# A change to a kernel

A Trainium2 kernel in raw Bass. Each change is traced through the code before it is run; then its result is given, and at the end why.

## The inputs

The reference program's inputs, by name, type and shape:

~~~text
x: float32 [2, 1024, 256]
ctx_1024: float32 [2, 77, 256]
L0_attn_g1: float32 [256]
L0_attn_Wq: float32 [1024, 256]
L0_attn_Wkv: float32 [128, 256]
L0_attn_Wout: float32 [256, 1024]
L0_attn_g2: float32 [256]
L0_xattn_W_q: float32 [256, 256]
L0_xattn_b_q: float32 [256]
L0_xattn_W_k: float32 [256, 256]
L0_xattn_b_k: float32 [256]
L0_xattn_W_v: float32 [256, 256]
L0_xattn_b_v: float32 [256]
L0_xattn_W_out: float32 [256, 256]
L0_xattn_b_out: float32 [256]
L0_ffn_w_router: float32 [256, 4]
L0_ffn_w_v: float32 [4, 256, 2048]
L0_ffn_w_proj: float32 [4, 1024, 256]
~~~

## The kernel

This version passes the check below. Parts that the changes do not touch are left out, as marked.

~~~python
import itertools
from contextlib import ExitStack
import concourse.bass as bass
from concourse import mybir
F32 = mybir.dt.float32
F32R = mybir.dt.float32r
I32 = mybir.dt.int32
ACT = mybir.ActivationFunctionType
ALU = mybir.AluOpType
AX = mybir.AxisListType
P = 128
BATCH, SEQ, DIM = 2, 1024, 256
TOKENS = BATCH * SEQ
TILES = TOKENS // P
TPB = SEQ // P
CH = DIM // P
HEADS, DH = 16, 64
GROUPS = 4
HPG = HEADS // GROUPS
QKV = HEADS * DH + 2 * DH
NQ = 3
QB = QKV // NQ
QH = (HEADS + 2) // 2
CTX, CPAD = 77, 80
XH, XD = 16, 16
HK = XH * CPAD
HKC = HK // P
HALF = HKC // CH
SB = 4 * CTX
EXP, HID = 4, 1024
SORTED = TOKENS // P + EXP - 1
ROW = DIM + 1
EPS = 1e-5
SIM_SCALE = 16.0
MASKED = -64.0
RING = 4
KV = TPB + 2
XS = 5
WB = 3
STAGES = [
    ("heads_out", 3, -1, 1), ("probs_turn", 0, -3, 1), ("q_norm", 0, 1, 2), ("probs_turn", 1, -3, 2),
    ("z2_turn", 0, -2, 3), ("q_norm", 1, 1, 3), ("out_turn", 0, -1, 5.5), ("probs_turn", 2, -3, 4),
    ("out_turn", 1, -1, 6.5), ("xq", 0, -2, 6), ("k_double", 0, 1, 4), ("v_parts", 0, 1, 5), ("q_turn", 0, 1, 7), ("q_low", 0, 1, 8),
    ("q_turn", 1, 1, 11), ("q_low", 1, 1, 12), ("q_turn", 2, 1, 14), ("q_low", 2, 1, 15),
    ("probs_v", 0, -3, 7), ("out_proj", 0, -1, 10), ("norm_x", 0, 2, 7), ("heads_out", 0, 0, 9),
    ("scores", 0, -2, 10), ("z_turn", 0, 2, 11), ("xa_norm", 0, -1, 13),
    ("scores", 1, -2, 12), ("xo_turn", 0, -3, 14), ("scores", 2, -2, 15),
    ("x1_stats", 0, -1, 16), ("probs_exp", 0, -2, 15), ("heads_out", 1, 0, 17),
    ("scores", 3, -2, 18), ("z2_norm", 0, -1, 20), ("qkv", 0, 2, 19), ("probs_exp", 1, -2, 19),
    ("xattn_out", 0, -3, 20), ("qkv", 1, 2, 21), ("probs_sum", 0, -2, 21),
    ("qkv_squares", 0, 2, 22), ("qkv", 2, 2, 23), ("probs_sum", 1, -2, 22), ("x2_norm", 0, -3, 23),
    ("qkv_squares", 1, 2, 24), ("logits", 0, -3, 24), ("heads_out", 2, 0, 25), ("logits", 1, -3, 26),
    ("qkv_sums", 0, 2, 26), ("logits", 2, -3, 27), ("qkv_sums", 1, 2, 28), ("logits", 3, -3, 29),
]
STAGES = [(name, part, shift, (at + 0.01 * n) / 33) for n, (name, part, shift, at) in enumerate(STAGES)]
X_PARTS = [(0, 2), (2, TPB), (TPB, TILES)]
ONCE = [("kv", 0, -2, 6, 0), ("kv", 1, -2, 6, 0), ("kv", 2, -2, 7, 0), ("kv", 3, -2, 7, 0),
        ("stats", 1, -2, 7, 0), ("blocks", 0, -1, 7, 0), ("stats", 2, 3, 3, 0), ("blocks", 0, 4, 3, 1)]
ONCE += [("v_turn", n, slot, 5 + n, b) for b, slot in ((0, 0), (1, 5)) for n in range(3)]
READER = {
    "kv": ["dve"] * 4, "z_turn": ["act"], "qkv": ["act"] * 3, "q_turn": ["dve"] * 3,
    "heads_out": ["dve"] * 4, "out_turn": ["act"] * 2, "out_proj": ["dve"], "z2_turn": ["act"],
    "xq": ["act"], "scores": ["dve"] * 4, "probs_turn": ["act"] * 3, "probs_v": ["dve"], "xo_turn": ["act"],
    "xattn_out": ["dve"], "v_turn": ["act"] * 3,
}
LN = 4
AHEAD = 3
LATER = {"pe": 0, "dve": 2, "act": 3, "pool": 3}
AT_THE_END = {"xattn_out": 0.61, "x2_norm": 0.70, "logits": 0.72}
UNITS = 2 * EXP * CH
EARLY = [("weights_high", 0, TILES - 1, 24), ("weights_low", 0, TILES - 1, 27)]
EARLY += [("weights_high", 1, TILES, 0), ("weights_low", 1, TILES, 1), ("weights_high", 2, TILES, 1), ("weights_low", 2, TILES, 2),
          ("weights_high", 3, TILES, 4), ("weights_low", 3, TILES, 5), ("weights_high", 4, TILES, 6), ("weights_low", 4, TILES, 7)]
EARLY += [("weights_high", 5, TILES + 1, 1), ("weights_low", 5, TILES + 1, 2), ("weights_high", 6, TILES + 1, 3),
          ("weights_low", 6, TILES + 1, 4), ("weights_high", 7, TILES + 1, 5), ("weights_low", 7, TILES + 1, 6)]
EARLY += [("weights_high", 8, TILES + 2, 0), ("weights_low", 8, TILES + 2, 0), ("weights_high", 9, TILES + 2, 2),
          ("weights_low", 9, TILES + 2, 3)]
EARLY_UNITS = 10
RAW = 4
IDLE_POSITIONS = 8
MIN_POSITIONS = 8
FIRST_SLOT, LAST_SLOT = -2, TILES - 1 + 3
def plan_steps():
    steps, start = [], []
    for t in range(TILES):
        for g in range(GROUPS):
            start.append(len(steps))
            steps += [(t, g, j) for j in range(t % TPB + 1)]
    start.append(len(steps))
    return steps, start
def lows_early(here):
    owed = []
    for stages in here:
        n = 0
        while n < len(stages):
            name, part, t = stages[n]
            if name in READER:
                for entry in owed:
                    entry[1] += 1
                for key, _ in [entry for entry in owed if entry[1] >= WB]:
                    for later in here:
                        if key in later:
                            later.remove(key)
                    n = stages.index((name, part, t))
                    stages.insert(n, key)
                    n += 1
                owed = [entry for entry in owed if entry[1] < WB]
                if name == "q_turn":
                    owed.append([("q_low", part, t), 0])
            elif name == "q_low":
                owed = [entry for entry in owed if entry[0] != (name, part, t)]
            n += 1
def plan_side(start, freed):
    positions, side = [], []
    counts = {e: sum(1 for q, _ in freed if q == e) for e in ("act", "dve")}
    turned = {}
    def fill(name, part, t):
        if name == "q_low":
            counts["dve"] += 1
            freed[turned[part, t]] = ("dve", counts["dve"])
        if name not in READER:
            return None
        if name == "q_turn":
            turned[part, t] = len(freed)
            freed.append(None)
            return len(freed) - 1
        e = READER[name][part]
        counts[e] += 1
        freed.append((e, counts[e]))
        return len(freed) - 1
    for slot in range(FIRST_SLOT, LAST_SLOT + 1):
        if 0 <= slot < TILES:
            own = range(start[GROUPS * slot], start[GROUPS * (slot + 1)])
            ks = []
            most = len(own) - AHEAD
            for n, k in enumerate(own[:most]):
                ks += [k] + [None] * (max(most, MIN_POSITIONS - AHEAD) * (n + 1) // most - len(ks) - 1)
            ks += own[most:]
        else:
            ks = [None] * IDLE_POSITIONS
        here = [[] for _ in ks]
        placed = []
        for name, part, shift, at in STAGES:
            n = int(at * len(ks))
            if name == "heads_out" and shift == 0 and 0 <= slot < TILES:
                n = max(n, ks.index(start[GROUPS * slot + part + 1] - 1) + 2)
                n = min(n, len(ks) - 1)
            if slot > TILES and name in AT_THE_END:
                at = AT_THE_END[name]
                n = int(at * len(ks))
            if name == "heads_out" and part == 3:
                n = 1
            if name == "out_turn":
                n = max(n, 1)
            placed.append((n, at, name, part, slot + shift))
        for n, at, name, part, t in sorted(placed):
            if not 0 <= t < TILES:
                continue
            here[n].append((name, part, t))
        for name, n, its_slot, at in EARLY:
            if slot == its_slot:
                here[at].append((name, n, TILES))
        for name, n, its_slot, at, b in ONCE:
            if slot == its_slot:
                here[at].append((name, n, b))
        if slot == -1:
            ks += [None] * max(LATER.values())
            here += [[] for _ in range(max(LATER.values()))]
        lows_early(here)
        positions += ks
        side += [[(name, part, t, fill(name, part, t)) for name, part, t in stages] for stages in here]
    return positions, side
def build(nc, x, wqkv_t, wout_t, g1, g2, ctx_t, xwq_t, xwk_t, xwv_t, xwout_t, biases, xbout,
          wr_t, w_v, w_proj, out):
    steps, group_start = plan_steps()
    N_STEPS = len(steps)
    freed = []
    positions, side = plan_side(group_start, freed)
    group_end = {group_start[n + 1] - 1: n for n in range(len(group_start) - 1)}
    job_of = {(name, part, t): job for here in side for name, part, t, job in here}
    N_SIDE = len(freed)
    x_rows = x.rearrange("(t p) d -> p t d", p=P)
    with ExitStack() as keep:
        def sem(name):
            return keep.enter_context(nc.semaphore(name))
        def sb(ctx, name, shape, dt=F32):
            return ctx.enter_context(nc.sbuf_tensor(name, shape, dt))
# ... lines 188 to 191 left out
        xall = sb(keep, "xall", [P, TILES, ROW])
        ident = sb(keep, "ident", [P, P])
        half = sb(keep, "half", [P, HEADS + 2])
        logits = sb(keep, "logits", [P, TILES, EXP])
# ... lines 196 to 200 left out
        early = ExitStack()
# ... lines 202 to 247 left out
        xa = sb(early, "xa", [P, DIM])
        xc = sb(early, "xc", [P, DIM])
        z2 = sb(early, "z2", [P, DIM])
        z3 = sb(early, "z3", [P, DIM])
        junk = sb(early, "junk", [P, DIM])
        wrb = sb(early, "wrb", [P, EXP, DIM])
        g2b = sb(early, "g2b", [P, DIM])
        boutb = sb(early, "boutb", [P, DIM])
        st2 = sb(early, "st2", [P, 6])
        mv2 = sb(early, "mv2", [P, LN, 2])
        ri2 = sb(early, "ri2", [P, LN, 1])
        rs2 = sb(early, "rs2", [P, LN, 1])
        rl = sb(early, "rl", [P, HPG])
        mx = sb(early, "mx", [P, XH])
        sm = sb(early, "sm", [P, XH])
# ... lines 263 to 289 left out
        end = sb(late, "end", [P, EXP + 1])
# ... lines 291 to 297 left out
        S = [keep.enter_context(nc.psum_tensor(f"S{n}", [P, 512], F32)) for n in range(AHEAD)]
        O = [keep.enter_context(nc.psum_tensor(f"O{n}", [P, 512], F32)) for n in range(2)]
        W = [keep.enter_context(nc.psum_tensor(f"W{n}", [P, 512], F32)) for n in range(WB)]
        HT = [W[2], S[2]]
        sorted_rows = nc.dram_tensor("sorted_rows", [SORTED * P, ROW], F32, kind="Internal").ap()
# ... lines 303 to 335 left out
        pv_done = sem("pv_done")
        ot_ready = sem("ot_ready")
        rl_ready = sem("rl_ready")
        ln_step = sem("ln_step")
        ln_root = sem("ln_root")
        qn_ready = sem("qn_ready")
        ln_self = sem("ln_self")
        xa_ready = sem("xa_ready")
        x1_ready = sem("x1_ready")
        xa_step = sem("xa_step")
        z2_ready = sem("z2_ready")
# ... lines 347 to 353 left out
        z3_ready = sem("z3_ready")
# ... lines 355 to 384 left out
        def halves_of(part):
            return [(slice(DH * n, DH * (n + 1)), slice(8 * part + n, 8 * part + 8, 2)) for n in range(2)]
        def freed_wait(eng, job):
            if job >= WB:
                who, n = freed[job - WB]
                eng.wait_ge(act_freed if who == "act" else dve_freed, n)
        def store(pool, n):
            pool.wait_ge(res_ready, n + 1)
            pool.indirect_dma_start(out=out, out_offset=bass.IndirectOffsetOnAxis(
                ap=xs[:, n % XS, DIM:ROW].bitcast(I32), axis=0), in_=res[:, n % 2, :], in_offset=None,
                bounds_check=TOKENS - 1, oob_is_err=False).then_inc(stored[n % 2], 16)
        def program(engine):
            for n in range(len(positions) + LATER[engine]):
                k = positions[n] if n < len(positions) else None
                m = n - LATER[engine]
                yield k, side[m] if m >= 0 else []
        def on_diagonal(k):
            return steps[k][2] == steps[k][0] % TPB
        def freed_count(name, part, t):
            return freed[job_of[name, part, t]][1]
        def job_count(name, part, t):
            return job_of[name, part, t] + 1
        @block.sync
        def _(sp):
            def load_x(n):
                lo, hi = X_PARTS[n]
                sp.dma_start(xall[:, lo:hi, 0:DIM], x_rows[:, lo:hi, :]).then_inc(x_in[n], 16)
            load_x(0)
            sp.dma_start(wk[:], xwk_t.rearrange("(c p) n -> p c n", p=P)).then_inc(kv_in, 16)
            sp.dma_start(wv[:], xwv_t.rearrange("(c p) n -> p c n", p=P)).then_inc(kv_in, 16)
            sp.dma_start(ctxs[:], ctx_t.rearrange("(c p) n -> p c n", p=P)).then_inc(kv_in, 16)
            sp.dma_start(bcol[:], biases).then_inc(kv_in, 16)
            load_x(1)
            sp.dma_start(wq2[:], xwq_t.rearrange("(c p) n -> p c n", p=P)).then_inc(wk_in, 16)
            sp.dma_start(wo2[:], xwout_t.rearrange("(c p) n -> p c n", p=P)).then_inc(wk_in, 16)
            sp.dma_start(wout[:], wout_t.rearrange("(c p) n -> p c n", p=P)).then_inc(wo_in, 16)
            sp.dma_start(g2b[:], g2.rearrange("(a n) -> a n", a=1).broadcast_to([P, DIM])).then_inc(rows_in, 16)
            sp.dma_start(boutb[:], xbout.rearrange("(a n) -> a n", a=1).broadcast_to([P, DIM])).then_inc(rows_in, 16)
            sp.dma_start(wrb[:], wr_t.rearrange("(a e) n -> a e n", a=1).broadcast_to([P, EXP, DIM])).then_inc(rows_in, 16)
            load_x(2)
            sp.wait_ge(x_in[2], 16)
            sp.wait_ge(consts, 12)
            for n in range(SORTED):
                sp.dma_start(sorted_rows[n * P:(n + 1) * P, :], pad_row[:]).then_inc(pad_out, 16)
            def load_raw(n):
                e, c, a = n // (2 * CH), n // 2 % CH, n % 2
                if n >= RAW:
                    sp.wait_ge(wlo_ready, n - RAW + 1)
                sp.dma_start(raw[:, n % RAW, :], w_v[e, c * P:(c + 1) * P, a * HID:(a + 1) * HID])\
                    .then_inc(raw_in[n % RAW], 16)
            sp.wait_ge(bd_ready, 2 * CH * BATCH)
            sp.wait_ge(side_ready, job_count("v_turn", 2, 1))
            for n in range(RAW):
                load_raw(n)
            sp.wait_ge(side_ready, job_count("q_turn", 2, TILES - 1))
            sp.wait_ge(v_ready, 2 * TILES)
            for e in range(EXP):
                sp.dma_start(wps[:, e], w_proj[e].rearrange("(c p) n -> p c n", p=P)).then_inc(ffn_w, 16)
            for n in range(RAW, UNITS):
                load_raw(n)
            sp.wait_ge(scattered, 16 * TILES)
            for n in range(SORTED):
                if n >= XS:
                    sp.wait_ge(stored[(n - XS) % 2], 16 * ((n - XS) // 2 + 1))
                sp.dma_start(xs[:, n % XS, :], sorted_rows[n * P:(n + 1) * P, :]).then_inc(xs_in[n % XS], 16)
        @block.gpsimd
        def _(pool):
            nc.gpsimd.memset(ident[:], 0.0).then_inc(consts, 1)
            nc.gpsimd.memset(tri[:], 1.0).then_inc(consts, 1)
            nc.gpsimd.memset(below[:], MASKED).then_inc(consts, 1)
            nc.gpsimd.memset(own[:], 1.0).then_inc(consts, 1)
            nc.gpsimd.memset(half[:], -0.5).then_inc(consts, 1)
            nc.gpsimd.memset(ones[:], 1.0).then_inc(consts, 1)
            nc.gpsimd.memset(pad_row[:], 0.0).then_inc(consts, 1)
            pool.wait_ge(consts, 7)
            nc.gpsimd.affine_select(out=ident[:], in_=ident[:], compare_op=ALU.not_equal, fill=1.0, base=0,
# ... lines 461 to 475 left out
            def roots_of_x(n):
                lo, hi = X_PARTS[n]
                pool.wait_ge(stats_in, n + 1)
                nc.gpsimd.tensor_tensor(rstd[:, lo:hi], rin[:, lo:hi], half[:, 0:hi - lo], ALU.pow).then_inc(rstd_ok, 1)
            roots_of_x(0)
            n_root = 0
            def root():
                nonlocal n_root
                n_root += 1
                pool.wait_ge(ln_step, n_root)
                nc.gpsimd.tensor_tensor(rs2[:, n_root % LN, :], ri2[:, n_root % LN, :], half[:, 0:1], ALU.pow).then_inc(ln_root, 1)
            for k, stages in program("pool"):
                for name, part, t, job in stages:
                    if name == "stats":
                        roots_of_x(part)
                    elif name == "qkv_sums" and part == 1:
# ... lines 492 to 494 left out
                        nc.gpsimd.tensor_tensor(rn[:, 0:HEADS + 1], ssc[:, 0:HEADS + 1], half[:, 0:HEADS + 1],
                                                ALU.pow).then_inc(rn_ready, 1)
                    elif name == "v_parts":
                        pool.wait_ge(qn_ready, 2 * t + 2)
                        if t >= KV:
                            pool.wait_ge(pv_done, group_start[GROUPS * TPB * ((t - KV) // TPB + 1)])
                        vs = t % KV
                        nc.gpsimd.tensor_copy(vhi[:, vs, 0:DH], qn[:, HEADS + 1, :]).then_inc(v_ready, 1)
                        pool.wait_ge(v_ready, 2 * t + 1)
                        nc.gpsimd.tensor_tensor(vlo[:, vs, 0:DH], qn[:, HEADS + 1, :], vhi[:, vs, 0:DH].bitcast(F32),
                                                ALU.subtract).then_inc(v_ready, 1)
                    elif name == "out_proj":
                        root()
                    elif name == "xa_norm":
                        pool.wait_ge(rows_in, 48)
                        pool.wait_ge(xa_ready, t + 1)
                        nc.gpsimd.tensor_tensor(xa[:], xa[:], g2b[:], ALU.mult).then_inc(xa_step, 1)
                        pool.wait_ge(xa_step, t + 1)
                        nc.gpsimd.tensor_tensor(xall[:, t, 0:DIM], xall[:, t, 0:DIM], xa[:], ALU.add)\
                            .then_inc(x1_ready, 1)
                    elif name == "x1_stats":
                        root()
                    elif name == "z2_norm":
                        pool.wait_ge(z2_ready, t + 1)
                        nc.gpsimd.tensor_tensor(xall[:, t, 0:DIM], xall[:, t, 0:DIM], boutb[:], ALU.add)\
                            .then_inc(x1b_ready, 1)
                    elif name == "xattn_out":
                        root()
            pool.wait_ge(pad_out, 16 * SORTED)
            pool.wait_ge(x2_ready, TILES)
            pool.wait_ge(logit_ready, TILES)
            nc.gpsimd.iota(tnum_i[:], pattern=[[1, SORTED + 1]], base=0, channel_multiplier=0).then_inc(tile_num, 1)
            pool.wait_ge(pos_ready, 1)
            for t in range(TILES):
                pool.indirect_dma_start(out=sorted_rows, out_offset=bass.IndirectOffsetOnAxis(ap=pos_i[:, t:t + 1], axis=0),
                                        in_=xall[:, t, :], in_offset=None).then_inc(scattered, 16)
            for n in range(SORTED):
                pool.wait_ge(f_step, n + 1)
                nc.gpsimd.tensor_tensor(frs[:], fri[:], half[:, 0:1], ALU.pow).then_inc(f_root, 1)
                if n >= 3:
                    store(pool, n - 3)
# ... lines 536 to 541 left out
        def _(act):
            def carry_off(G_):
                act.wait_ge(pv_done, group_start[G_ + 1])
                if G_ >= 2:
                    act.wait_ge(rl_ready, G_ - 1)
                nc.scalar.copy(oT[0:DH + 1, G_ % 2, :], O[G_ % 2][0:DH + 1, :]).then_inc(ot_ready, 1)
            def weights_high(n):
                if n == 0:
                    act.wait_ge(side_ready, job_count("qkv", NQ - 1, TILES - 1))
                elif n < 8:
                    act.wait_ge(pv_done, N_STEPS)
                elif n < 11:
                    act.wait_ge(side_ready, job_count("out_proj", 0, TILES - 1))
                elif n < 13:
                    act.wait_ge(side_ready, job_count("scores", 3, TILES - 1))
                act.wait_ge(raw_in[n % RAW], 16 * (n // RAW + 1))
                nc.scalar.copy(whl[:, n, 0, :], raw[:, n % RAW, :]).then_inc(whi_ready, 1)
            act.dma_start(g1c[:], g1).then_inc(w_in, 16)
            act.dma_start(wqkv[:], wqkv_t.rearrange("(c p) n -> p c n", p=P)).then_inc(w_in, 16)
            for n, (k, stages) in enumerate(program("act")):
# ... lines 562 to 572 left out
                for name, part, t, job in stages:
# ... lines 574 to 637 left out
                    elif name == "probs_turn":
# ... lines 639 to 642 left out
                        nc.scalar.copy(pT[:, 4 * part:4 * part + c, :].rearrange("p c q -> p (c q)"),
                                       W[job % WB][:, 0:c * P]).then_inc(act_freed, 1)
            act.wait_ge(act_freed, max(n for e, n in freed if e == "act"))
            act.wait_ge(pe_ready, 2 * TILES)
            act.wait_ge(qth_ready, 5 * TILES)
# ... lines 648 to 653 left out
            def rows_high(n):
                act.wait_ge(f_turn, n + 1)
                if n >= 1:
                    act.wait_ge(up_ready, 2 * n)
                nc.scalar.copy(fzh[:].rearrange("p c n -> p (c n)"), W[0][:, 0:DIM]).then_inc(fzh_ready, 1)
            def hidden_out(n):
                for c in range(2):
                    act.wait_ge(h_turned, 2 * n + c + 1)
                    if n >= 2 and c == 0:
                        act.wait_ge(down_ready, n - 1)
                    nc.scalar.copy(hT[n % 2][:, 4 * c:4 * c + 4, :].rearrange("p c q -> p (c q)"), HT[c][:]).then_inc(hT_ready, 1)
# ... lines 665 to 675 left out
            hidden_out(SORTED - 1)
        @block.vector
        def _(dve):
            n_ln = 0
            n_used = 0
            n_self = 0
            def own_step(ins):
                nonlocal n_self
                n_self += 1
                ins.then_inc(ln_self, 1)
                dve.wait_ge(ln_self, n_self)
            def root_of(src):
                nonlocal n_ln
                n_ln += 1
                n = n_ln % LN
                own_step(nc.vector.bn_stats(st2[:], src))
                own_step(nc.vector.bn_aggr(mv2[:, n, :], st2[:]))
                if n_ln > LN:
                    dve.wait_ge(ln_root, n_ln - LN)
                nc.vector.tensor_scalar(ri2[:, n, :], mv2[:, n, 1:2], EPS, None, ALU.add).then_inc(ln_step, 1)
            def normed(out_, src):
                nonlocal n_used
                n_used += 1
                dve.wait_ge(ln_root, n_used)
                return nc.vector.tensor_scalar(out_, src, mv2[:, n_used % LN, 0:1], rs2[:, n_used % LN, :],
                                               ALU.subtract, ALU.mult)
            def weights_low(n):
                dve.wait_ge(whi_ready, n + 1)
                nc.vector.tensor_tensor(whl[:, n, 1, :], raw[:, n % RAW, :], whl[:, n, 0, :].bitcast(F32),
                                        ALU.subtract).then_inc(wlo_ready, 1)
# ... lines 706 to 711 left out
            def statistics(n):
                lo, hi = X_PARTS[n]
                dve.wait_ge(x_in[n], 16)
                for t in range(lo, hi):
                    nc.vector.bn_stats(stat[:, t, :], xall[:, t, 0:DIM]).then_inc(stats_ok, 1)
                for t in range(lo, hi):
                    dve.wait_ge(stats_ok, t + lo + 1)
                    nc.vector.bn_aggr(mv[:, t, :], stat[:, t, :]).then_inc(stats_ok, 1)
                dve.wait_ge(stats_ok, 2 * hi)
                nc.vector.tensor_scalar(rin[:, lo:hi], mv[:, lo:hi, 1], 1.0 + EPS, EPS * EPS, ALU.mult, ALU.add)\
                    .then_inc(stats_in, 1)
            def blocks(b):
                for m in range(CH):
                    for dst, src in ((kbd, m), (vbd, CH + m)):
                        nc.vector.tensor_tensor(dst[:, b, m], own[:], kvT[:, src, b, :].unsqueeze(1).broadcast_to([P, 8, CPAD]),
                                                ALU.mult).then_inc(bd_ready, 1)
# ... lines 728 to 736 left out
            for k, stages in program("dve"):
# ... lines 738 to 744 left out
                for name, part, t, job in stages:
# ... lines 746 to 788 left out
                    elif name == "q_low":
                        bank = W[job_of["q_turn", part, t] % WB]
                        if part < 2:
                            for n, (rows, heads) in enumerate(halves_of(part)):
                                other = slice(DH, P) if n == 0 else slice(0, DH)
                                dve.wait_ge(qth_ready, 5 * t + 2 * part + n + 1)
                                low = nc.vector.tensor_tensor(qT[t % 2][other, heads, :],
                                                              bank[rows, :].rearrange("p (h q) -> p h q", q=P),
                                                              qT[t % 2][rows, heads, :].bitcast(F32), ALU.subtract)
                                low.then_inc(dve_freed if n else qtl_ready, 1)
                        else:
                            dve.wait_ge(qth_ready, 5 * t + 5)
                            nc.vector.tensor_tensor(kT[:, t % KV, 1, :], bank[:, 0:P], kT[:, t % KV, 0, :].bitcast(F32),
                                                    ALU.subtract).then_inc(dve_freed, 1)
                    elif name == "heads_out":
                        dve.wait_ge(side_ready, job + 1)
                        src = W[job % WB][:, 0:HPG * (DH + 1)].rearrange("p (h d) -> p h d", d=DH + 1)
                        if part > 0 or t > 0:
                            dve.wait_ge(dve_freed, freed_count("heads_out", (part - 1) % GROUPS, t if part else t - 1))
                        nc.vector.reciprocal(rl[:], src[:, :, DH]).then_inc(rl_ready, 1)
                        dve.wait_ge(rl_ready, GROUPS * t + part + 1)
                        if t >= 2 and part == 0:
                            dve.wait_ge(side_ready, job_count("out_turn", 1, t - 2))
                        nc.vector.tensor_tensor(
                            on[t % 2][:, part * DIM:(part + 1) * DIM].rearrange("p (h d) -> p h d", d=DH),
                            src[:, :, 0:DH], rl[:].unsqueeze(2).broadcast_to([P, HPG, DH]), ALU.mult)\
                            .then_inc(dve_freed, 1)
                    elif name == "out_proj":
                        dve.wait_ge(side_ready, job + 1)
                        if t >= 1:
                            dve.wait_ge(xa_ready, t)
                        nc.vector.tensor_copy(xc[:], W[job % WB][:, 0:DIM]).then_inc(dve_freed, 1)
                        dve.wait_ge(dve_freed, freed[job][1])
                        root_of(xc[:])
                    elif name == "xa_norm":
                        if t >= 1:
                            dve.wait_ge(x1_ready, t)
                        normed(xa[:], xc[:]).then_inc(xa_ready, 1)
                    elif name == "x1_stats":
                        dve.wait_ge(x1_ready, t + 1)
                        root_of(xall[:, t, 0:DIM])
                    elif name == "z2_norm":
                        if t >= 1:
                            dve.wait_ge(side_ready, job_count("z2_turn", 0, t - 1))
                        normed(z2[:], xall[:, t, 0:DIM]).then_inc(z2_ready, 1)
                    elif name == "scores":
                        dve.wait_ge(side_ready, job + 1)
                        if t >= 1 and part == 0:
                            dve.wait_ge(side_ready, job_count("probs_turn", 2, t - 1))
                        src = W[job % WB][:, 0:SB].rearrange("p (h k) -> p h k", k=CTX)
                        nc.vector.tensor_reduce(mx[:, 4 * part:4 * part + 4], src, AX.X, ALU.max).then_inc(mx_ready, 1)
                        dve.wait_ge(mx_ready, 4 * t + part + 1)
                        nc.vector.tensor_tensor(sc[:, 4 * part:4 * part + 4, 0:CTX], src,
# ... lines 842 to 854 left out
                    elif name == "probs_v":
                        dve.wait_ge(side_ready, job + 1)
                        dve.wait_ge(rsm_ready, t + 1)
                        if t >= 1:
                            dve.wait_ge(side_ready, job_count("xo_turn", 0, t - 1))
                        nc.vector.tensor_tensor(xo[:].rearrange("p (h d) -> p h d", d=XD),
                                                W[job % WB][:, 0:DIM].rearrange("p (h d) -> p h d", d=XD),
                                                rsm[:].unsqueeze(2).broadcast_to([P, XH, XD]), ALU.mult)\
                            .then_inc(dve_freed, 1)
                    elif name == "xattn_out":
# ... lines 865 to 867 left out
                            .then_inc(dve_freed, 1)
                        dve.wait_ge(dve_freed, freed[job][1])
                        dve.sem_inc(x2_ready, 1)
                        root_of(xall[:, t, 0:DIM])
                    elif name == "weights_low":
                        weights_low(part)
                    elif name == "x2_norm":
                        normed(z3[:], xall[:, t, 0:DIM]).then_inc(z3_ready, 1)
                    elif name == "logits":
                        dve.wait_ge(rows_in, 48)
                        dve.wait_ge(z3_ready, t + 1)
                        own_step(nc.vector.tensor_tensor_reduce(junk[:], z3[:], wrb[:, part, :], 1.0, 0.0, ALU.mult, ALU.add,
                                                                logits[:, t, part:part + 1]))
# ... lines 881 to 883 left out
            def r(ins):
                nonlocal n_r
                n_r += 1
                ins.then_inc(route, 1)
                dve.wait_ge(route, n_r)
# ... lines 889 to 932 left out
            def f(ins):
                nonlocal n_f
                n_f += 1
                ins.then_inc(f_self, 1)
                dve.wait_ge(f_self, n_f)
            for n in range(EARLY_UNITS, UNITS):
                weights_low(n)
            def norm_rows(n):
                src = xs[:, n % XS, 0:DIM]
                dve.wait_ge(xs_in[n % XS], 16 * (n // XS + 1))
                f(nc.vector.bn_stats(fst[:], src))
                f(nc.vector.bn_aggr(fmv[:], fst[:]))
                nc.vector.tensor_scalar(fri[:], fmv[:, 1:2], EPS, None, ALU.add).then_inc(f_step, 1)
                dve.wait_ge(f_root, n + 1)
                if n >= 1:
                    dve.wait_ge(f_turn, n)
                nc.vector.tensor_scalar(fz[:], src, fmv[:, 0:1], frs[:], ALU.subtract, ALU.mult).then_inc(fz_ready, 1)
            def rows_low(n):
                dve.wait_ge(fzh_ready, n + 1)
                nc.vector.tensor_tensor(fzl[:].rearrange("p c n -> p (c n)"), W[0][:, 0:DIM],
                                        fzh[:].rearrange("p c n -> p (c n)").bitcast(F32), ALU.subtract)\
                    .then_inc(fzT_ready, 1)
            def add_rows(n):
                dve.wait_ge(down_ready, n + 1)
                if n >= 2:
                    dve.wait_ge(stored[n % 2], 16 * (n // 2))
                nc.vector.tensor_tensor(res[:, n % 2, :], xs[:, n % XS, 0:DIM], W[1][:, 0:DIM], ALU.add)\
                    .then_inc(res_ready, 1)
# ... lines 961 to 977 left out
        def _(pe):
# ... lines 979 to 995 left out
            def values_of(k):
                t, g, j = steps[k]
                G_ = GROUPS * t + g
# ... lines 999 to 1146 left out
            def turn_rows(n):
                pe.wait_ge(fz_ready, n + 1)
                if n >= 1:
                    pe.wait_ge(fzT_ready, n)
                for c in range(CH):
                    mm = nc.tensor.transpose(W[0][:, c * P:(c + 1) * P], fz[:, c * P:(c + 1) * P], ident[:])
                mm.then_inc(f_turn, 1)
# ... lines 1154 to 1168 left out
            def turn_hidden(n):
                pe.wait_ge(h_ready, 2 * n + 2)
                for q in range(2):
                    if n >= 1:
                        pe.wait_ge(hT_ready, 2 * (n - 1) + q + 1)
                    for c in range(4):
                        mm = nc.tensor.transpose(HT[q][:, c * P:(c + 1) * P],
                                                 gate[:, n % 2, (4 * q + c) * P:(4 * q + c + 1) * P], ident[:])
                    mm.then_inc(h_turned, 1)
            def down(n, expert):
                if n >= 1:
                    pe.wait_ge(res_ready, n)
                flat = wps[:].rearrange("p e c n -> p (e c n)")
                for c in range(HID // P):
                    if c % 4 == 0:
                        pe.wait_ge(hT_ready, 2 * n + c // 4 + 1)
                    at = expert * (HID // P * DIM) + c * DIM
                    mm = nc.tensor.matmul(W[1][:, 0:DIM], hT[n % 2][:, c, :], flat[:, bass.ds(at, DIM)],
                                          start=c == 0, stop=c == HID // P - 1)
                mm.then_inc(down_ready, 1)
# ... lines 1189 to 1201 left out
ONEHOT_STEPS = 10
ROUTE_STEPS = 34
def kernel(**inputs):
# ... lines 1205 to 1228 left out
    for name, a in arrays.items():
        a = np.ascontiguousarray(a)
        feed[f"in_{name}"] = a
        args[name] = nc.dram_tensor(f"in_{name}", a.shape, mybir.dt.from_np(a.dtype), kind="ExternalInput").ap()
    out = nc.dram_tensor("out_0", (TOKENS, DIM), F32, kind="ExternalOutput").ap()
# ... lines 1234 to 1237 left out
~~~

## The check

Each version is built for the chip and then run in the instruction-level simulator with its race detector on. The run must end, and the outputs must be finite and agree with the reference within bounds. A version can fail by a data race, a semaphore race, a deadlock, NaN or inf, wrong values, a read of memory that it has not written, or a refusal by the build. The simulator fills memory that was never written with NaN and refuses most reads of bytes that still belong to an earlier tile.

## Change 1, to the kernel above

~~~diff
--- before.py
+++ after.py
@@ -38,21 +38,41 @@
 XS = 5
 WB = 3
 STAGES = [
-    ("heads_out", 3, -1, 1), ("probs_turn", 0, -3, 1), ("q_norm", 0, 1, 2), ("probs_turn", 1, -3, 2),
-    ("z2_turn", 0, -2, 3), ("q_norm", 1, 1, 3), ("out_turn", 0, -1, 5.5), ("probs_turn", 2, -3, 4),
-    ("out_turn", 1, -1, 6.5), ("xq", 0, -2, 6), ("k_double", 0, 1, 4), ("v_parts", 0, 1, 5), ("q_turn", 0, 1, 7), ("q_low", 0, 1, 8),
-    ("q_turn", 1, 1, 11), ("q_low", 1, 1, 12), ("q_turn", 2, 1, 14), ("q_low", 2, 1, 15),
-    ("probs_v", 0, -3, 7), ("out_proj", 0, -1, 10), ("norm_x", 0, 2, 7), ("heads_out", 0, 0, 9),
-    ("scores", 0, -2, 10), ("z_turn", 0, 2, 11), ("xa_norm", 0, -1, 13),
-    ("scores", 1, -2, 12), ("xo_turn", 0, -3, 14), ("scores", 2, -2, 15),
-    ("x1_stats", 0, -1, 16), ("probs_exp", 0, -2, 15), ("heads_out", 1, 0, 17),
-    ("scores", 3, -2, 18), ("z2_norm", 0, -1, 20), ("qkv", 0, 2, 19), ("probs_exp", 1, -2, 19),
-    ("xattn_out", 0, -3, 20), ("qkv", 1, 2, 21), ("probs_sum", 0, -2, 21),
-    ("qkv_squares", 0, 2, 22), ("qkv", 2, 2, 23), ("probs_sum", 1, -2, 22), ("x2_norm", 0, -3, 23),
-    ("qkv_squares", 1, 2, 24), ("logits", 0, -3, 24), ("heads_out", 2, 0, 25), ("logits", 1, -3, 26),
-    ("qkv_sums", 0, 2, 26), ("logits", 2, -3, 27), ("qkv_sums", 1, 2, 28), ("logits", 3, -3, 29),
+    ("q_norm", 0, 1, 2), ("q_norm", 1, 1, 3), ("k_double", 0, 1, 4), ("v_parts", 0, 1, 5), ("q_turn", 0, 1, 7), ("q_low", 0, 1, 8),
+    ("norm_x", 0, 2, 7), ("heads_out", 0, 0, 9), ("z_turn", 0, 2, 11), ("q_turn", 1, 1, 11), ("q_low", 1, 1, 12),
+    ("q_turn", 2, 1, 14), ("q_low", 2, 1, 15), ("heads_out", 1, 0, 17), ("qkv", 0, 2, 19), ("qkv", 1, 2, 21),
+    ("qkv_squares", 0, 2, 22), ("qkv", 2, 2, 23), ("qkv_squares", 1, 2, 24), ("heads_out", 2, 0, 25),
+    ("qkv_sums", 0, 2, 26), ("qkv_sums", 1, 2, 28),
 ]
 STAGES = [(name, part, shift, (at + 0.01 * n) / 33) for n, (name, part, shift, at) in enumerate(STAGES)]
+CHAIN = [
+    ("heads_out", 3, None, 2), ("out_turn", 0, ("heads_out", 3), 4), ("out_turn", 1, ("out_turn", 0), 1),
+    ("out_proj", 0, ("out_turn", 1), 4), ("xa_norm", 0, ("out_proj", 0), 3), ("x1_stats", 0, ("xa_norm", 0), 3),
+    ("z2_norm", 0, ("x1_stats", 0), 3), ("z2_turn", 0, ("z2_norm", 0), 3), ("xq", 0, ("z2_turn", 0), 4),
+    ("scores", 0, ("xq", 0), 4), ("scores", 1, ("scores", 0), 1), ("probs_exp", 0, ("scores", 1), 1),
+    ("scores", 2, ("scores", 1), 2), ("scores", 3, ("scores", 2), 1), ("probs_exp", 1, ("scores", 3), 1),
+    ("probs_sum", 0, ("probs_exp", 0), 2), ("probs_sum", 1, ("probs_exp", 1), 2), ("probs_turn", 0, ("probs_exp", 1), 4),
+    ("probs_turn", 1, ("probs_turn", 0), 1), ("probs_turn", 2, ("probs_turn", 1), 1), ("probs_v", 0, ("probs_turn", 2), 4),
+    ("xo_turn", 0, ("probs_v", 0), 3), ("xattn_out", 0, ("xo_turn", 0), 4), ("x2_norm", 0, ("xattn_out", 0), 3),
+] + [("logits", e, ("logits", e - 1) if e else ("x2_norm", 0), 1) for e in range(EXP)]
+HAZARDS = {
+    ("heads_out", 3): [("out_turn", 1, 2)], ("out_turn", 0): [("out_proj", 0, 1)], ("out_proj", 0): [("xa_norm", 0, 1)],
+    ("x1_stats", 0): [("z2_norm", 0, 1)], ("z2_norm", 0): [("z2_turn", 0, 1)], ("z2_turn", 0): [("xq", 0, 1)],
+    ("xq", 0): [("scores", 3, 1)], ("scores", 0): [("probs_turn", 2, 1), ("probs_sum", 1, 1)],
+    ("probs_turn", 0): [("probs_v", 0, 1)], ("probs_sum", 1): [("probs_v", 0, 1)], ("probs_v", 0): [("xo_turn", 0, 1)],
+    ("xo_turn", 0): [("xattn_out", 0, 1)], ("xattn_out", 0): [("x2_norm", 0, 1)], ("x2_norm", 0): [("logits", 3, 1)],
+}
+COST = {
+    "heads_out": (0.65, 0), "q_norm": (0.75, 0), "k_double": (0.2, 0), "q_low": (1.4, 0), "norm_x": (0.4, 0),
+    "qkv_sums": (0.8, 0), "out_proj": (1.2, 0), "xa_norm": (0.4, 0), "x1_stats": (0.8, 0), "z2_norm": (0.4, 0),
+    "scores": (1.0, 0), "probs_sum": (0.85, 0), "probs_v": (0.42, 0), "xattn_out": (1.2, 0), "x2_norm": (0.4, 0),
+    "logits": (0.47, 0), "stats": (3.0, 0), "blocks": (3.3, 0), "kv": (0.4, 0), "q_turn": (0, 1.2), "qkv": (0, 0.48),
+    "qkv_squares": (0, 0.65), "out_turn": (0, 0.6), "z_turn": (0, 0.38), "z2_turn": (0, 0.38), "xq": (0, 0.72),
+    "probs_exp": (0, 0.72), "probs_turn": (0, 0.6), "xo_turn": (0, 0.37), "v_turn": (0, 0.5), "v_parts": (0, 0),
+    "weights_high": (0, 1.04), "weights_low": (1.22, 0),
+}
+ROOM = (1.3, 1.3)
+TAIL = 90
 X_PARTS = [(0, 2), (2, TPB), (TPB, TILES)]
 ONCE = [("kv", 0, -2, 6, 0), ("kv", 1, -2, 6, 0), ("kv", 2, -2, 7, 0), ("kv", 3, -2, 7, 0),
         ("stats", 1, -2, 7, 0), ("blocks", 0, -1, 7, 0), ("stats", 2, 3, 3, 0), ("blocks", 0, 4, 3, 1)]
@@ -63,23 +83,18 @@
     "xq": ["act"], "scores": ["dve"] * 4, "probs_turn": ["act"] * 3, "probs_v": ["dve"], "xo_turn": ["act"],
     "xattn_out": ["dve"], "v_turn": ["act"] * 3,
 }
-LN = 4
+LN = 2
+KINDS = ("attention", "tokens", "router")
 AHEAD = 3
 LATER = {"pe": 0, "dve": 2, "act": 3, "pool": 3}
-AT_THE_END = {"xattn_out": 0.61, "x2_norm": 0.70, "logits": 0.72}
 UNITS = 2 * EXP * CH
-EARLY = [("weights_high", 0, TILES - 1, 24), ("weights_low", 0, TILES - 1, 27)]
-EARLY += [("weights_high", 1, TILES, 0), ("weights_low", 1, TILES, 1), ("weights_high", 2, TILES, 1), ("weights_low", 2, TILES, 2),
-          ("weights_high", 3, TILES, 4), ("weights_low", 3, TILES, 5), ("weights_high", 4, TILES, 6), ("weights_low", 4, TILES, 7)]
-EARLY += [("weights_high", 5, TILES + 1, 1), ("weights_low", 5, TILES + 1, 2), ("weights_high", 6, TILES + 1, 3),
-          ("weights_low", 6, TILES + 1, 4), ("weights_high", 7, TILES + 1, 5), ("weights_low", 7, TILES + 1, 6)]
-EARLY += [("weights_high", 8, TILES + 2, 0), ("weights_low", 8, TILES + 2, 0), ("weights_high", 9, TILES + 2, 2),
-          ("weights_low", 9, TILES + 2, 3)]
-EARLY_UNITS = 10
+EARLY = {0: None, 1: ("out_turn", 0), 2: ("out_turn", 1), 3: ("xa_norm", 0), 4: ("z2_norm", 0), 5: ("z2_turn", 0), 6: ("xq", 0),
+         7: ("probs_sum", 1), 8: ("probs_turn", 0), 9: ("probs_turn", 2), 10: ("probs_v", 0)}
+EARLY_UNITS = len(EARLY)
 RAW = 4
 IDLE_POSITIONS = 8
 MIN_POSITIONS = 8
-FIRST_SLOT, LAST_SLOT = -2, TILES - 1 + 3
+FIRST_SLOT = -2
 def plan_steps():
     steps, start = [], []
     for t in range(TILES):
@@ -128,8 +143,11 @@
         counts[e] += 1
         freed.append((e, counts[e]))
         return len(freed) - 1
-    for slot in range(FIRST_SLOT, LAST_SLOT + 1):
-        if 0 <= slot < TILES:
+    positions, placed = [], []
+    def put(at, name, part, t, order):
+        placed[at].append((t, order, name, part))
+    for slot in range(FIRST_SLOT, TILES):
+        if slot >= 0:
             own = range(start[GROUPS * slot], start[GROUPS * (slot + 1)])
             ks = []
             most = len(own) - AHEAD
@@ -138,37 +156,56 @@
             ks += own[most:]
         else:
             ks = [None] * IDLE_POSITIONS
-        here = [[] for _ in ks]
-        placed = []
-        for name, part, shift, at in STAGES:
+        first = len(positions)
+        positions += ks
+        placed += [[] for _ in ks]
+        for order, (name, part, shift, at) in enumerate(STAGES):
             n = int(at * len(ks))
-            if name == "heads_out" and shift == 0 and 0 <= slot < TILES:
+            if name == "heads_out" and slot >= 0:
                 n = max(n, ks.index(start[GROUPS * slot + part + 1] - 1) + 2)
                 n = min(n, len(ks) - 1)
-            if slot > TILES and name in AT_THE_END:
-                at = AT_THE_END[name]
-                n = int(at * len(ks))
-            if name == "heads_out" and part == 3:
-                n = 1
-            if name == "out_turn":
-                n = max(n, 1)
-            placed.append((n, at, name, part, slot + shift))
-        for n, at, name, part, t in sorted(placed):
-            if not 0 <= t < TILES:
-                continue
-            here[n].append((name, part, t))
-        for name, n, its_slot, at in EARLY:
-            if slot == its_slot:
-                here[at].append((name, n, TILES))
+            if 0 <= slot + shift < TILES:
+                put(first + n, name, part, slot + shift, order - len(STAGES))
         for name, n, its_slot, at, b in ONCE:
             if slot == its_slot:
-                here[at].append((name, n, b))
+                placed[first + at].append((TILES, len(placed[first + at]), name, n, b))
+        if slot == TILES - 1:
+            placed[first + 24].append((TILES, 0, "weights_high", 0, TILES))
+            placed[first + 27].append((TILES, 0, "weights_low", 0, TILES))
         if slot == -1:
-            ks += [None] * max(LATER.values())
-            here += [[] for _ in range(max(LATER.values()))]
-        lows_early(here)
-        positions += ks
-        side += [[(name, part, t, fill(name, part, t)) for name, part, t in stages] for stages in here]
+            positions += [None] * max(LATER.values())
+            placed += [[] for _ in range(max(LATER.values()))]
+    last = len(positions)
+    positions += [None] * TAIL
+    placed += [[] for _ in range(TAIL)]
+    load = [[sum(COST[entry[2]][e] for entry in entries) for e in range(2)] for entries in placed]
+    at_of = {}
+    for t in range(TILES):
+        end = positions.index(start[GROUPS * (t + 1)] - 1)
+        for order, (name, part, behind, lag) in enumerate(CHAIN):
+            at = end + lag if behind is None else at_of[(*behind, t)] + lag
+            if t > 0:
+                at = max(at, at_of[name, part, t - 1])
+            for other, its_part, back in HAZARDS.get((name, part), []):
+                if t >= back:
+                    at = max(at, at_of[other, its_part, t - back])
+            while at < last and any(COST[name][e] and load[at][e] and load[at][e] + COST[name][e] > ROOM[e] for e in range(2)):
+                at += 1
+            at_of[name, part, t] = at
+            put(at, name, part, t, order)
+            for e in range(2):
+                load[at][e] += COST[name][e]
+    here = []
+    anchors = {anchor: n for n, anchor in EARLY.items() if anchor}
+    for entries in placed:
+        here.append([])
+        for entry in sorted(entries, key=lambda entry: entry[:2]):
+            name, part, t = entry[2], entry[3], entry[4] if len(entry) > 4 else entry[0]
+            here[-1].append((name, part, t))
+            if t == TILES - 1 and (name, part) in anchors:
+                here[-1] += [("weights_high", anchors[name, part], TILES), ("weights_low", anchors[name, part], TILES)]
+    lows_early(here)
+    side = [[(name, part, t, fill(name, part, t)) for name, part, t in stages] for stages in here]
     return positions, side
 def build(nc, x, wqkv_t, wout_t, g1, g2, ctx_t, xwq_t, xwk_t, xwv_t, xwout_t, biases, xbout,
           wr_t, w_v, w_proj, out):
@@ -254,9 +291,9 @@
         g2b = sb(early, "g2b", [P, DIM])
         boutb = sb(early, "boutb", [P, DIM])
         st2 = sb(early, "st2", [P, 6])
-        mv2 = sb(early, "mv2", [P, LN, 2])
-        ri2 = sb(early, "ri2", [P, LN, 1])
-        rs2 = sb(early, "rs2", [P, LN, 1])
+        mv2 = [sb(early, f"mv2{n}", [P, LN, 2]) for n in range(len(KINDS))]
+        ri2 = [sb(early, f"ri2{n}", [P, LN, 1]) for n in range(len(KINDS))]
+        rs2 = [sb(early, f"rs2{n}", [P, LN, 1]) for n in range(len(KINDS))]
         rl = sb(early, "rl", [P, HPG])
         mx = sb(early, "mx", [P, XH])
         sm = sb(early, "sm", [P, XH])
@@ -336,8 +373,8 @@
         pv_done = sem("pv_done")
         ot_ready = sem("ot_ready")
         rl_ready = sem("rl_ready")
-        ln_step = sem("ln_step")
-        ln_root = sem("ln_root")
+        ln_step = [sem(f"ln_step_{kind}") for kind in KINDS]
+        ln_root = [sem(f"ln_root_{kind}") for kind in KINDS]
         qn_ready = sem("qn_ready")
         ln_self = sem("ln_self")
         xa_ready = sem("xa_ready")
@@ -478,12 +515,10 @@
                 pool.wait_ge(stats_in, n + 1)
                 nc.gpsimd.tensor_tensor(rstd[:, lo:hi], rin[:, lo:hi], half[:, 0:hi - lo], ALU.pow).then_inc(rstd_ok, 1)
             roots_of_x(0)
-            n_root = 0
-            def root():
-                nonlocal n_root
-                n_root += 1
-                pool.wait_ge(ln_step, n_root)
-                nc.gpsimd.tensor_tensor(rs2[:, n_root % LN, :], ri2[:, n_root % LN, :], half[:, 0:1], ALU.pow).then_inc(ln_root, 1)
+            def root(kind, t):
+                pool.wait_ge(ln_step[kind], t + 1)
+                nc.gpsimd.tensor_tensor(rs2[kind][:, t % LN, :], ri2[kind][:, t % LN, :], half[:, 0:1], ALU.pow)\
+                    .then_inc(ln_root[kind], 1)
             for k, stages in program("pool"):
                 for name, part, t, job in stages:
                     if name == "stats":
@@ -504,7 +539,7 @@
                         nc.gpsimd.tensor_tensor(vlo[:, vs, 0:DH], qn[:, HEADS + 1, :], vhi[:, vs, 0:DH].bitcast(F32),
                                                 ALU.subtract).then_inc(v_ready, 1)
                     elif name == "out_proj":
-                        root()
+                        root(0, t)
                     elif name == "xa_norm":
                         pool.wait_ge(rows_in, 48)
                         pool.wait_ge(xa_ready, t + 1)
@@ -513,13 +548,13 @@
                         nc.gpsimd.tensor_tensor(xall[:, t, 0:DIM], xall[:, t, 0:DIM], xa[:], ALU.add)\
                             .then_inc(x1_ready, 1)
                     elif name == "x1_stats":
-                        root()
+                        root(1, t)
                     elif name == "z2_norm":
                         pool.wait_ge(z2_ready, t + 1)
                         nc.gpsimd.tensor_tensor(xall[:, t, 0:DIM], xall[:, t, 0:DIM], boutb[:], ALU.add)\
                             .then_inc(x1b_ready, 1)
                     elif name == "xattn_out":
-                        root()
+                        root(2, t)
             pool.wait_ge(pad_out, 16 * SORTED)
             pool.wait_ge(x2_ready, TILES)
             pool.wait_ge(logit_ready, TILES)
@@ -676,28 +711,22 @@
             hidden_out(SORTED - 1)
         @block.vector
         def _(dve):
-            n_ln = 0
-            n_used = 0
             n_self = 0
             def own_step(ins):
                 nonlocal n_self
                 n_self += 1
                 ins.then_inc(ln_self, 1)
                 dve.wait_ge(ln_self, n_self)
-            def root_of(src):
-                nonlocal n_ln
-                n_ln += 1
-                n = n_ln % LN
+            def root_of(kind, t, src):
                 own_step(nc.vector.bn_stats(st2[:], src))
-                own_step(nc.vector.bn_aggr(mv2[:, n, :], st2[:]))
-                if n_ln > LN:
-                    dve.wait_ge(ln_root, n_ln - LN)
-                nc.vector.tensor_scalar(ri2[:, n, :], mv2[:, n, 1:2], EPS, None, ALU.add).then_inc(ln_step, 1)
-            def normed(out_, src):
-                nonlocal n_used
-                n_used += 1
-                dve.wait_ge(ln_root, n_used)
-                return nc.vector.tensor_scalar(out_, src, mv2[:, n_used % LN, 0:1], rs2[:, n_used % LN, :],
+                own_step(nc.vector.bn_aggr(mv2[kind][:, t % LN, :], st2[:]))
+                if t >= LN:
+                    dve.wait_ge(ln_root[kind], t - LN + 1)
+                nc.vector.tensor_scalar(ri2[kind][:, t % LN, :], mv2[kind][:, t % LN, 1:2], EPS, None, ALU.add)\
+                    .then_inc(ln_step[kind], 1)
+            def normed(kind, t, out_, src):
+                dve.wait_ge(ln_root[kind], t + 1)
+                return nc.vector.tensor_scalar(out_, src, mv2[kind][:, t % LN, 0:1], rs2[kind][:, t % LN, :],
                                                ALU.subtract, ALU.mult)
             def weights_low(n):
                 dve.wait_ge(whi_ready, n + 1)
@@ -819,18 +848,18 @@
                             dve.wait_ge(xa_ready, t)
                         nc.vector.tensor_copy(xc[:], W[job % WB][:, 0:DIM]).then_inc(dve_freed, 1)
                         dve.wait_ge(dve_freed, freed[job][1])
-                        root_of(xc[:])
+                        root_of(0, t, xc[:])
                     elif name == "xa_norm":
                         if t >= 1:
                             dve.wait_ge(x1_ready, t)
-                        normed(xa[:], xc[:]).then_inc(xa_ready, 1)
+                        normed(0, t, xa[:], xc[:]).then_inc(xa_ready, 1)
                     elif name == "x1_stats":
                         dve.wait_ge(x1_ready, t + 1)
-                        root_of(xall[:, t, 0:DIM])
+                        root_of(1, t, xall[:, t, 0:DIM])
                     elif name == "z2_norm":
                         if t >= 1:
                             dve.wait_ge(side_ready, job_count("z2_turn", 0, t - 1))
-                        normed(z2[:], xall[:, t, 0:DIM]).then_inc(z2_ready, 1)
+                        normed(1, t, z2[:], xall[:, t, 0:DIM]).then_inc(z2_ready, 1)
                     elif name == "scores":
                         dve.wait_ge(side_ready, job + 1)
                         if t >= 1 and part == 0:
@@ -868,11 +897,11 @@
                             .then_inc(dve_freed, 1)
                         dve.wait_ge(dve_freed, freed[job][1])
                         dve.sem_inc(x2_ready, 1)
-                        root_of(xall[:, t, 0:DIM])
+                        root_of(2, t, xall[:, t, 0:DIM])
                     elif name == "weights_low":
                         weights_low(part)
                     elif name == "x2_norm":
-                        normed(z3[:], xall[:, t, 0:DIM]).then_inc(z3_ready, 1)
+                        normed(2, t, z3[:], xall[:, t, 0:DIM]).then_inc(z3_ready, 1)
                     elif name == "logits":
                         dve.wait_ge(rows_in, 48)
                         dve.wait_ge(z3_ready, t + 1)
~~~

### Trace

Step 1. The hunks, in order.
- STAGES loses the cross-attention chain, heads_out part 3 and out_turn; the stages of shift 0, 1 and 2 stay.
- New tables CHAIN, HAZARDS, COST, ROOM and TAIL.
- LN goes from 4 to 2. KINDS is new. EARLY becomes anchors. LAST_SLOT and AT_THE_END are gone.
- plan_side places STAGES per slot, then packs CHAIN per tile by load; lows_early runs once over all positions.
- mv2, ri2 and rs2 become three tiles each; ln_step and ln_root become lists of three semaphores.
- root, root_of and normed take a kind and t as index in place of running counters, and their callers follow.

Step 2. Space and legality. The old mv2, ri2 and rs2 take 4*2*4 + 4*4 + 4*4 = 64 bytes per partition; the new ones take 3*(16+8+8) = 96. Growth is 32 bytes before any padding. Operands keep their form: `rs2[kind][:, t % LN, :]` is [P, 1] in SBUF, as before. Four more semaphores are added; the full count cannot be formed. Nothing is found here.

Step 3. Does the smaller ring LN = 2 let a slot be overwritten early? `ri2` of tile t waits `ln_root[kind] >= t - LN + 1`, so the Pool read of tile t-2 is finished. `mv2` of tile t is written before that wait, but bn_aggr of t-2 was consumed by normed of t-2. For kind 0, HAZARDS puts out_proj(t) at or after xa_norm(t-1), and the wait on `xa_ready, t` holds xc until normed(t-1) completed. That covers t-2 also, since xa_ready increments on completion of the engine's in-order instructions. For kind 1, z2_norm(t-1) is in HAZARDS of x1_stats(t), and z2_norm(t-2) is followed by z2_ready, the Pool's z2_norm and later chain waits. Each kind now has its own counter, so reordering between kinds is harmless. No clash shows.

Step 4. Positions of the first slots, by hand. Tile 0 has one step per group: steps 0 to 3, and start[4] = 4. In slot 0, `most` = 4 - 3 = 1, and the list becomes [0] plus four None, then 1, 2, 3: 8 positions, with step 3 at position 7. Tile 1 has two steps per group: 4 to 11, most = 5, and ks = [4, ..., 11] with no None: 8 positions.

Step 5. DVE load in slot 1 from STAGES, with int(at * 8).
- q_norm 0 (2.00), q_norm 1 (3.01) and k_double (4.02) over 33 times 8 all give 0. Load 0.75 + 0.75 + 0.2 = 1.7.
- v_parts and q_turn 0 give 1; q_low 0: 8.05*8/33 = 1.95, so 1; norm_x: 7.06*8/33 = 1.71, so 1. DVE load 1.4 + 0.4 = 1.8.
- q_low 1: 12.10*8/33 = 2.93, so 2. DVE load 1.4.
- q_low 2: 15.12*8/33 = 3.67, so 3.
- heads_out 0: 9.07*8/33 = 2.2, so 2, but `ks.index(start[GROUPS * slot + part + 1] - 1) + 2` = index of step 5, which is 1, plus 2 = 3. It lands at 3, and the load there is 1.4 + 0.65 = 2.05.
- heads_out 1: int 4.15 = 4, but step 7 is at index 3, plus 2 = 5. qkv 0 is at 4 and loads only the other engine. DVE load at 4 is 0.
No entry of ONCE falls in slot 1.

Step 6. Where does heads_out(3, t=0) go? It is the first thing CHAIN places. `end` is slot 0 position 7, lag 2 gives slot 1 position 1. t is 0, so neither the previous-tile rule nor HAZARDS applies. The loop advances while `load[at][e] and load[at][e] + COST[name][e] > ROOM[e]`: position 1 has 1.8 + 0.65 > 1.3; position 2 has 1.4 + 0.65 = 2.05 > 1.3; position 3 has 2.05 + 0.65 > 1.3; position 4 has load 0, so it stops. heads_out(3, 0) sits at slot 1 position 4, after heads_out(0, 1) at position 3.

Step 7. Could later processing put them back in order? Sorting acts only within one position. lows_early removes and inserts only q_low keys. `program` shifts the whole list by one constant per engine. So VectorE meets heads_out(0, 1) first.

Step 8. The waits on that engine. For part 0, t = 1 the code says `dve.wait_ge(dve_freed, freed_count("heads_out", (part - 1) % GROUPS, t if part else t - 1))`, which names heads_out(3, 0). freed counts are issued by `fill` in side order, so heads_out(3, 0) has a larger dve count than heads_out(0, 1). The printed increments of dve_freed all come from VectorE instructions, one per counted job, and those owed by the named job lie behind this wait in the same stream. In the old table heads_out 3 was forced to `n = 1` of the next slot, ahead of heads_out 0; the new placement dropped that, and HAZARDS lists no heads_out 0 constraint.

Step 9. Would a spare increment of dve_freed in an omitted line rescue it? A second count says no. After the reciprocal comes `dve.wait_ge(rl_ready, GROUPS * t + part + 1)`, that is 5. Earlier reciprocals are heads_out 0, 1 and 2 of tile 0, each with one `rl_ready` increment in the printed code, and this one makes 4. The fifth would come from heads_out(3, 0), still behind. The engine stops in either case. The other engines' later waits on dve_freed and rl_ready (for example `act.wait_ge(rl_ready, G_ - 1)`) then hold them too.

Step 10. Does anything fail before that? At build time, `freed_count` and `job_count` look up names that exist for every tile, since CHAIN covers parts 0 to 3 as before. The tail: the unloaded chain of tile 15 sums to about 60 positions after its end, against TAIL = 90, so an index beyond `placed` looks unlikely. The order of weights_high 0 to 10 follows the chain, and 1 to 7 come after the last step, matching `pv_done, N_STEPS`. Up to slot 1 the executed work is mostly the unchanged front end, so no race is seen to precede the stop. The omitted bodies of kernel, plan_side, scores_of and values_of stay unjudged.

Step 11. Weighing. The layer-norm rings hold. The load-based packing moves heads_out(3, 0) behind heads_out(0, 1) by plain arithmetic, independent of timing, and VectorE then waits on its own later increment, twice over. This is certain on every schedule and is met early. The forecast is a hang.

Verdict before the run: it deadlocks (chance of passing: 4 in 100).

### Result

The version deadlocked.

~~~text
DeadlockException: Deadlock detected!
simulate(): machine quiescent with 23 timeline(s) still parked — deadlock:
  Core 0: DVE waits for an instruction of its own.
  Core 0: DVE is stuck at I-3631 (Reciprocal, kernel.py:837): dve_freed (Sem112) is 15 and must be >= 18. DVE I-3633 (TensorTensor, kernel.py:841) would add 1, but comes 1 instruction after this wait, on the same engine; 212 more instructions would add to it.
  Co
~~~

## Trying a fix

Steps 6 to 8 found it. The reciprocal of heads_out(0, 1) needs dve_freed 18, which heads_out(3, 0) would supply later on DVE; the count is 15. The message is cut after these lines. Repair must keep heads_out 3 at `end + lag` and keep its follower out_turn early.

~~~diff
--- before.py
+++ after.py
@@ -181,7 +181,9 @@
     load = [[sum(COST[entry[2]][e] for entry in entries) for e in range(2)] for entries in placed]
     at_of = {}
-    for t in range(TILES):
+    for late, t in itertools.product((False, True), range(TILES)):
         end = positions.index(start[GROUPS * (t + 1)] - 1)
         for order, (name, part, behind, lag) in enumerate(CHAIN):
+            if (order >= 5) != late:
+                continue
             at = end + lag if behind is None else at_of[(*behind, t)] + lag
             if t > 0:
@@ -190,5 +192,6 @@
                 if t >= back:
                     at = max(at, at_of[other, its_part, t - back])
-            while at < last and any(COST[name][e] and load[at][e] and load[at][e] + COST[name][e] > ROOM[e] for e in range(2)):
+            while behind is not None and at < last and any(COST[name][e] and load[at][e] and load[at][e] + COST[name][e] > ROOM[e]
+                                                            for e in range(2)):
                 at += 1
             at_of[name, part, t] = at
~~~

heads_out 3 now stays at position 1 of the next slot, while heads_out 0 starts at 2 or later. Placing the attention half of every tile first also keeps out_turn(1, t - 2) ahead of heads_out(0, t), which waits for it; later-chain load could otherwise push it past. HAZARDS of the first five stages stay among themselves. Left-out waits and the later chain remain the risk; a pass is likelier than not. Chance of passing: 74 in 100.

The patched version passed the check.

The run passed, so the deadlock is gone in the simulator; the patched version was not run on a chip. The patch cures the fault. The repair did not have to keep `heads_out` 3 at exactly `end + lag`; for this wait it only has to come before the next tile's `heads_out` 0. It gives up `ROOM` for `heads_out` 3, and later stages lose their tile-by-tile priority. The `late` hunk was not tested alone, so its need is not proven. The `out_turn` entry in `HAZARDS` could still move part 3, since no rule ties it to the next tile's `heads_out` 0.

## Why change 1 failed

The rule comes from the code, and the Trainium skill's page "TensorE: Matmul & The Clock Gate" agrees, with its strict FIFO queue for VectorE: an engine cannot pass a wait that only its own later instructions can meet. Before the change, `n = 1` placed part 3 in the next slot ahead of that slot's `heads_out` 0, whatever the load. A chip would hang too, since the wait is in the program itself.

The trace in hindsight. Steps 6 to 8 decided it, and they hold: their positions, loads and waits come out the same on a recount. Step 10 is wrong to count `plan_side` among the omitted bodies, since the kernel and the diff print it whole. Its reason for the lookups is also false: `CHAIN` holds only part 3 of `heads_out`, and `STAGES` holds parts 0 to 2. The names do exist, from the two tables together.

The trace left the exact target at "a larger dve count", which the order in the printed code and the message both settle. That also answers step 9's doubt about a spare increment in a left-out line. Its second obstacle, `rl_ready`, goes with the same repair. Step 3 did not work through kind 2 of the norm rings; the run of the patched version reports no fault there. The trace also did not compare `out_turn` 1 of tile t - 2 with `heads_out` 0 of tile t, which waits for it.

To carry over. When a change can reorder the stages in an engine's stream, as a load-based packer does here, check each same-engine wait on a named earlier job, such as `freed_count` of the preceding `heads_out`, against the new order, working the first tiles by hand.
